# A change to a kernel

A Trainium2 kernel in raw Bass. Each change is traced through the code before it is run; then its result is given, and at the end why.

## The inputs

From the reference program:

~~~python
kernel_name = 'mk_adaln_d1_jaxref_r8_7e6d00'
_drawn_inputs = setup_inputs
def setup_inputs(seed: int=0):
    np.random.seed(seed)
    _w = jnp.asarray
    def _L0_attn_setup():
        import jax, jax.numpy as jnp
        import numpy as np
        B, S, D = (8, 256, 128)
        EPS = 1e-07
        def _loc_weights(steps):
            idx = jnp.arange(steps)
            location = jnp.abs(idx[None, :] - idx[:, None]).astype(jnp.float32)
            lw = 1.0 / (location + EPS) * (location != 0).astype(jnp.float32)
            return lw
        key = jax.random.key(seed)
        kx, kw = jax.random.split(key)
        x = jax.random.normal(kx, (B, S, D), dtype=jnp.float32)
        limit = float(np.sqrt(6.0 / (D + D)))
        W = jax.random.uniform(kw, (D, D), dtype=jnp.float32, minval=-limit, maxval=limit)
        b = jnp.zeros((D,), dtype=jnp.float32)
        return {'x': x, 'W': W, 'b': b}
    _L0_attn_in = _L0_attn_setup()
    def _L0_ffn_setup():
        import jax, jax.numpy as jnp
        import numpy as np
        D_MODEL, D_FF, N_EXPERTS, TOP_K = (128, 512, 8, 2)
        BATCH, SEQ = (2, 256)
        key = jax.random.key(seed)
        ks = jax.random.split(key, 10)
        s = 0.02
        return {'x': jax.random.normal(ks[0], (BATCH, SEQ, D_MODEL), jnp.float32), 'Wg': jax.random.normal(ks[1], (D_MODEL, N_EXPERTS), jnp.float32) * s, 'W1': jax.random.normal(ks[2], (N_EXPERTS, D_MODEL, D_FF), jnp.float32) * s, 'b1': jnp.zeros((N_EXPERTS, D_FF), jnp.float32), 'W2': jax.random.normal(ks[3], (N_EXPERTS, D_FF, D_MODEL), jnp.float32) * s, 'b2': jnp.zeros((N_EXPERTS, D_MODEL), jnp.float32), 'Ws1': jax.random.normal(ks[4], (D_MODEL, D_FF), jnp.float32) * s, 'bs1': jnp.zeros((D_FF,), jnp.float32), 'Ws2': jax.random.normal(ks[5], (D_FF, D_MODEL), jnp.float32) * s, 'bs2': jnp.zeros((D_MODEL,), jnp.float32)}
    _L0_ffn_in = _L0_ffn_setup()
    _L0_c = _w((lambda *s: np.random.randn(*s).astype(np.float32) * 0.05)(8, 128))
    _L0_wmod = _w((lambda *s: np.random.randn(*s).astype(np.float32) * 0.05)(128, 6 * 128) * 128 ** (-0.5))
    _d = {'L0_attn_x': _L0_attn_in['x'], 'L0_attn_W': _L0_attn_in['W'], 'L0_attn_b': _L0_attn_in['b'], 'L0_ffn_Wg': _L0_ffn_in['Wg'], 'L0_ffn_W1': _L0_ffn_in['W1'], 'L0_ffn_b1': _L0_ffn_in['b1'], 'L0_ffn_W2': _L0_ffn_in['W2'], 'L0_ffn_b2': _L0_ffn_in['b2'], 'L0_ffn_Ws1': _L0_ffn_in['Ws1'], 'L0_ffn_bs1': _L0_ffn_in['bs1'], 'L0_ffn_Ws2': _L0_ffn_in['Ws2'], 'L0_ffn_bs2': _L0_ffn_in['bs2'], 'L0_c': _L0_c, 'L0_wmod': _L0_wmod}
    _x0 = _d['L0_attn_x']
    _d['L0_attn_x'] = jax.random.normal(jax.random.fold_in(jax.random.key(seed), 1), (8, 1024, 128), dtype=_x0.dtype)
    del _x0
    return _d
def setup_inputs(seed=0):
    import zlib
    import numpy as np
    out = dict(_drawn_inputs(seed))
    spreads = {'L0_attn_b': (0.0, 0.8),
     'L0_ffn_b1': (0.0, 0.8),
     'L0_ffn_b2': (0.0, 0.462),
     'L0_ffn_bs1': (0.0, 0.8),
     'L0_ffn_bs2': (0.0, 0.336)}
    factors = {'L0_attn_W': 8.0,
     'L0_ffn_Wg': 2.872,
     'L0_ffn_W1': 5.207,
     'L0_ffn_W2': 4.073,
     'L0_ffn_Ws1': 3.706,
     'L0_ffn_Ws2': 2.849}
    for name, (base, spread) in spreads.items():
        noise = np.random.default_rng([zlib.crc32(name.encode()), seed]).standard_normal(out[name].shape)
        drawn = base * np.exp(spread * noise) if base else spread * noise
        out[name] = jnp.asarray(drawn.astype(out[name].dtype))
    for name, factor in factors.items():
        out[name] = (out[name] * factor).astype(out[name].dtype)
    return out
~~~

## The kernel

This version passes the check below. Parts that the changes do not touch are left out, as marked.

~~~python
from contextlib import ExitStack
import numpy as np
import concourse.bass as bass
from concourse import mybir
F32 = mybir.dt.float32
F32R = mybir.dt.float32r
I32 = mybir.dt.int32
U32 = mybir.dt.uint32
ALU = mybir.AluOpType
ACT = mybir.ActivationFunctionType
AX = mybir.AxisListType
P = 128
B, S, D = 8, 1024, 128
G = S // P
T = B * S
E, F = 8, 512
# ... lines 17 to 20 left out
SMALL = 256
K = TILE // P
# ... lines 23 to 27 left out
SPARE = E * REGION
# ... lines 29 to 34 left out
EPS_ATT = 1e-7
EPS_LN = 1e-5
# ... lines 37 to 41 left out
AHEAD = 2 + (B - 2) // 2
# ... lines 43 to 55 left out
class Chain:
    def __init__(self, eng, sem, start):
        self.eng, self.sem, self.start, self.n = eng, sem, start, 0
    def __call__(self, ins, wait=True):
        ins.then_inc(self.sem, 1)
        self.n += 1
        if wait:
            self.eng.wait_ge(self.sem, self.now())
    def now(self):
        return self.start + self.n
def adaln_moe(nc, x, c_t, wmod, w_att, b_att, wg, packs, out):
    with ExitStack() as ctx:
        def sb(name, shape, dt=F32):
            return ctx.enter_context(nc.sbuf_tensor(name, shape, dt))
        def ps(name, shape):
            return ctx.enter_context(nc.psum_tensor(name, shape, F32))
        def sem(name):
            return ctx.enter_context(nc.semaphore(name))
# ... lines 74 to 80 stand in the diff
        minus_half = sb("minus_half", [P, B * G])
        expert_no = sb("expert_no", [P, G, E])
# ... lines 83 to 94 left out
        mod = sb("mod", [P, B, 5, D])
# ... lines 96 to 102 left out
        shift = sb("shift", [P, B * G])
        stats2 = sb("stats2", [P, G, 6])
# ... lines 105 to 115 stand in the diff
        normal = [a.rearrange("p (g d) -> p g d", g=G) for a in
                  (w_ring[:, PACK:PACK + NORMAL], w_ring[:, PACK + NORMAL:PACK + 2 * NORMAL], rows_all[:, 0:NORMAL])]
        work = sb("work", [P, 4 * S + 2 * G * ROW])
        prob = work[:, 0:4 * S].rearrange("p (t s) -> p t s", t=4)
        att_gate = work[:, 4 * S:5 * S].rearrange("p (b d) -> p b d", b=B)
        silu_b = work[:, 5 * S:6 * S].rearrange("p (b q) -> p b q", b=B)
        h_hi, h_lo, q_hi, q_lo = ([sb(f"{n}{i}", [D, S], F32R) for i in range(2)] for n in ("h_hi", "h_lo", "q_hi", "q_lo"))
        watt_hi = sb("watt_hi", [D, D], F32R)
        watt_lo = sb("watt_lo", [D, D], F32R)
        den = sb("den", [P, G])
        rden = sb("rden", [P, G])
        row_1 = sb("row_1", [P, G, ROW])
        last_1 = work[:, 4 * S:4 * S + G * ROW].rearrange("p (g r) -> p g r", g=G)
        last_2 = work[:, 4 * S + G * ROW:4 * S + 2 * G * ROW].rearrange("p (g r) -> p g r", g=G)
# ... lines 130 to 164 left out
        rows_1, rows_2 = (row_1, last_1), (row_2, last_2)
# ... lines 166 to 175 left out
        score = ps("score", [P, 4, 512])
        value = ps("value", [P, 3, 512])
# ... lines 178 to 185 stand in the diff
        shared_loaded = sem("shared_loaded")
        const_ready = sem("const_ready")
# ... lines 188 to 193 left out
        last_step = sem("last_step")
# ... lines 195 to 203 left out
        ln1_pool_step = sem("ln1_pool_step")
        ln1_rstd = sem("ln1_rstd")
# ... lines 206 to 211 stand in the diff
        h_hi_ready = sem("h_hi_ready")
        h_split = sem("h_split")
# ... lines 214 to 217 left out
        qt_ready = sem("qt_ready")
        score_ready = sem("score_ready")
# ... lines 220 to 233 stand in the diff
        ln2_h = sem("ln2_h")
        second_rows = sem("second_rows")
        last_second = sem("last_second")
        h2t_ps_ready = sem("h2t_ps_ready")
# ... lines 238 to 245 left out
        rank_used = sem("rank_used")
        carried = sem("carried")
        slots_ready = sem("slots_ready")
        scattered = [sem(f"scattered{i}") for i in range(2)]
# ... lines 250 to 285 left out
        def wait(eng, on, count):
            if not isinstance(count, int) or count > 0:
                eng.wait_ge(on, count)
        def exists(b):
            return not isinstance(b, int) or 0 <= b < B
# ... lines 291 to 293 left out
        def wait_alone(eng, *waits):
            for on, v in waits:
                wait(eng, on, v)
                if not isinstance(v, int):
                    eng.sem_inc(places_passed, 1)
        @block.sync
        def _(sp):
# ... lines 301 to 315 left out
            for e in range(E):
                at = sp.value_load(pad_at[0:1, e:e + 1], min_val=0, max_val=SPARE - SMALL)
# ... lines 318 to 323 left out
            for par in range(2):
                sp.wait_ge(scattered[par], 16 * 2 * G * B // 2)
# ... lines 326 to 345 left out
            def store(i):
                b, half = fin_parts[i]
                sp.wait_ge(fin_ready, i + 1)
                at = slice(0, G) if half is None else slice(half * K, half * K + K)
                sp.dma_start(out_v[b, :, at.start * D:at.stop * D],
                             res[:, b * G + at.start:b * G + at.stop, :].rearrange("p g d -> p (g d)")).then_inc(stored, 16)
# ... lines 352 to 360 left out
        def _(pool):
            def rstd_1(b0, b1):
                pool.wait_ge(ln1_moments, b1)
                rs = rstd[:, b0 * G:b1 * G]
                nc.gpsimd.tensor_scalar(rs, moments[:, b0 * G:b1 * G, 1], EPS_LN, None, ALU.add).then_inc(ln1_pool_step, b1 - b0)
                pool.wait_ge(ln1_pool_step, b1)
                nc.gpsimd.tensor_tensor(rs, rs, minus_half[:, 0:(b1 - b0) * G], ALU.pow).then_inc(ln1_rstd, b1 - b0)
            step = Chain(pool, const_step, 0)
            nc.gpsimd.iota(lw_mask[:, :].rearrange("p (g q) -> p g q", q=P), pattern=[[1, 2 * G - 1], [G, P]],
# ... lines 370 to 381 stand in the diff
            step(nc.gpsimd.memset(ones[:, :], 1.0), wait=False)
            for rows in normal:
                step(nc.gpsimd.memset(rows[:, :, D:D + 1], 1.0), wait=False)
            pool.wait_ge(const_step, step.now())
            rstd_1(0, 1)
            step(nc.gpsimd.memset(carry[:, :], 0.0), wait=False)
            step(nc.gpsimd.memset(sums[:, :, :, :], 0.0), wait=False)
            for sums_of in prefix:
                step(nc.gpsimd.memset(sums_of[:, 0:G // 2, :], 0.0), wait=False)
            step(nc.gpsimd.iota(expert_no[:, :, :], pattern=[[0, G], [1, E]], base=0, channel_multiplier=0,
                                allow_small_or_imprecise_dtypes=True), wait=False)
            step(nc.gpsimd.iota(token_no[:, :], pattern=[[1, G]], base=0, channel_multiplier=G,
                                allow_small_or_imprecise_dtypes=True), wait=False)
            step(nc.gpsimd.iota(region_at[:, :], pattern=[[REGION, E]], base=0, channel_multiplier=0,
                                allow_small_or_imprecise_dtypes=True), wait=False)
            step(nc.gpsimd.iota(tile_no[:, :, :], pattern=[[1, LARGE_TILES], [0, E]], base=0, channel_multiplier=0,
                                allow_small_or_imprecise_dtypes=True), wait=False)
            step(nc.gpsimd.iota(pad_rows[:, :, D:D + 1].bitcast(I32), pattern=[[0, SMALL // P]], base=NOWHERE, channel_multiplier=0))
            nc.gpsimd.tensor_copy(carry[0:1, :], region_at[0:1, :]).then_inc(const_ready, 1)
            def modulation(b0, b1, start):
                pool.wait_ge(mod_evac, 2 * b1)
                step = Chain(pool, mod_step, start)
                for at in (0, 2):
                    shift_, scale = (mod[:, b0:b1, at + i, :] for i in range(2))
                    gate = att_gate[:, b0:b1, :] if at == 0 else mod[:, b0:b1, 4, :]
                    sz = half_sign[:, b0:b1, :]
                    step(nc.gpsimd.tensor_scalar(scale, scale, 1.0, None, ALU.add), wait=False)
                    step(nc.gpsimd.tensor_scalar(sz, gate, 0.0, -0.5, ALU.is_ge, ALU.add))
                    step(nc.gpsimd.tensor_tensor(gate, gate, sz, ALU.mult))
                    step(nc.gpsimd.tensor_scalar(gate, gate, 0.125, 4.0, ALU.max, ALU.mult))
                    step(nc.gpsimd.tensor_tensor(gate, gate, sz, ALU.mult))
                    if at == 0:
                        step(nc.gpsimd.tensor_tensor(scale, scale, gate, ALU.mult), wait=False)
                        step(nc.gpsimd.tensor_tensor(shift_, shift_, gate, ALU.mult))
                return start + step.n
            def add_shift(b):
                pool.wait_ge(ln1_xhat, b + 1)
# ... lines 419 to 438 stand in the diff
                                             (rows_1, rows_2)[k][b % 2][:, g, :], None).then_inc(scattered[b % 2], 16)
# ... lines 440 to 486 stand in the diff
                par, n = pos % RING, FRONT + CYCLE * i + pos
                if rows_of(pos) == TILE:
# ... lines 489 to 504 left out
        def _(act):
# ... lines 506 to 511 left out
            nc.scalar.activation(silu[:, :], c_sb[:, :], ACT.Exp, scale=-1.0).then_inc(silu_exp, 1)
            act.wait_ge(distance_ready, 1)
            nc.scalar.activation(lw[:, :], lw_mask[:, :], ACT.Abs).then_inc(distance_abs, 1)
            def modulation(n0, n1):
                for n in range(n0, n1):
                    act.wait_ge(mod_ps_ready, n + 1)
                    if n % 2 == 0:
                        nc.scalar.activation(att_gate[:, n // 2, :], value[:, n % 3, 2 * D:3 * D], ACT.Copy)
                        nc.scalar.activation(mod[:, n // 2, 0:2, :].rearrange("p m d -> p (m d)"),
                                             value[:, n % 3, 0:2 * D], ACT.Copy).then_inc(mod_evac, 1)
                    else:
                        nc.scalar.activation(mod[:, n // 2, 2:5, :].rearrange("p m d -> p (m d)"),
                                             value[:, n % 3, 0:3 * D], ACT.Copy).then_inc(mod_evac, 1)
# ... lines 525 to 531 stand in the diff
                                               scale=rstd[:, at:at + 1], bias=shift[:, at:at + 1])
                if g1 == G:
                    ins.then_inc(ln1_xhat, 1)
            def transposed(b, par, half, bank=misc[:, :]):
                wait_alone(act, (ht_ps_ready, 2 * b + half + 1))
                at = slice(half * 512, half * 512 + 512)
                nc.scalar.activation(h_f[half], bank, ACT.Identity,
                                     scale=mod_col[:, 2, bass.ds(b, 1)], bias=mod_col[:, 0, bass.ds(b, 1)]).then_inc(ht_ready, 1)
                act.wait_ge(ht_ready, 2 * b + half + 1)
                nc.scalar.activation(h_hi[par][:, at], h_f[half], ACT.Copy).then_inc(h_hi_ready, 1)
# ... lines 542 to 545 left out
            def weights(b, t):
                act.wait_ge(score_used, G * b + t + 1)
                nc.scalar.activation(prob[:, t % 4, :], prob[:, t % 4, :], ACT.Tanh).then_inc(tanh_done, 1)
                act.wait_ge(tanh_done, G * b + t + 1)
                nc.scalar.activation(prob[:, t % 4, :], prob[:, t % 4, :], ACT.Exp).then_inc(exp_done, 1)
            def second_copy(b):
                act.wait_ge(ln2_h, b + 1)
                nc.scalar.activation(rows_2[b % 2][:, :, 0:D], rows_1[b % 2][:, :, 0:D], ACT.Copy).then_inc(second_rows, 1)
            def stage_h2t(b, half, bank=misc[:, :]):
                act.wait_ge(h2t_ps_ready, 2 * b + half + 1)
                nc.scalar.activation(h2_t[:, b * S + half * 512:b * S + half * 512 + 512], bank, ACT.Identity,
                                     scale=mod_col[:, 3, b:b + 1], bias=mod_col[:, 1, b:b + 1]).then_inc(h2t_staged, 1)
            def gap_exponent(b):
                act.wait_ge(gap_ready, b + 1)
                nc.scalar.activation(gap_e[:, :], gap[:, :], ACT.Exp).then_inc(gap_exp, 1)
            def batch(b, par):
# ... lines 562 to 568 left out
                if exists(b - 2):
                    gap_exponent(b - 2)
# ... lines 571 to 575 left out
                if exists(b + 1):
                    transposed(b + 1, 1 - par, 1)
                weights(b, 2)
                if exists(b + 1):
# ... lines 580 to 583 left out
                if exists(b + 1):
                    queries(b + 1, 1 - par, 1)
                for part in ahead_2[1:2]:
                    normalise(b + 2, *part)
# ... lines 588 to 601 stand in the diff
                if b == 0:
                    normalise(b + 2)
# ... lines 604 to 614 left out
            def split_x(n, par, src):
                wait(act, up_ready, HALVES * (n - 1))
                rows = src.shape[-1]
                nc.scalar.activation(xt_hi[par][:, 0:rows], src, ACT.Copy).then_inc(x_hi_ready, 1)
# ... lines 619 to 628 left out
            def shared_rows(n):
                return h2_t[:, n * TILE:(n + 1) * TILE]
            act.wait_ge(shared_loaded, 16)
# ... lines 632 to 646 stand in the diff
            split_x(4, 0, shared_rows(4))
            relu(3, w_shared, 1)
            split_x(5, 1, shared_rows(5))
            gap_exponent(B - 1)
            act.wait_ge(h2t_staged, 2 * B)
            for n in range(4, FRONT):
                if 5 < n + 1 < FRONT:
                    split_x(n + 1, (n + 1) % 2, shared_rows(n + 1))
# ... lines 655 to 659 left out
            def expert_x(i, pos):
                act.wait_ge(xt_ps_ready, CYCLE * i + pos + 1)
                split_x(FRONT + CYCLE * i + pos, pos % 2, xt_ps[:, 0:rows_of(pos)])
# ... lines 663 to 695 left out
        def _(dve):
# ... lines 697 to 709 left out
            def shift_1(b0, b1):
                dve.wait_ge(ln1_rstd, b1)
                nc.vector.scalar_tensor_tensor(out=shift[:, b0 * G:b1 * G], in0=moments[:, b0 * G:b1 * G, 0], scalar=-1.0,
                                               in1=rstd[:, b0 * G:b1 * G], op0=ALU.mult, op1=ALU.mult).then_inc(ln1_ready, b1 - b0)
            def moments_2(b):
                moments_of(b, stats2, moments2, ln2_step, ln2_moments, (att_added, b + 1))
# ... lines 716 to 721 left out
            nc.vector.tensor_copy(silu_b[:, :, :], silu[:, :].rearrange("p (b o) -> p b o", o=1).to_broadcast([P, B, P])).then_inc(silu_ready, 1)
# ... lines 723 to 730 left out
            def location_weights(t):
                at = slice((G - 1 - t) * P, (G - t) * P)
                lw_chain(nc.vector.reciprocal(lw[:, at], lw[:, at]))
                lw_chain(nc.vector.scalar_tensor_tensor(out=lw[:, at], in0=lw_mask[:, at], scalar=0.0, in1=lw[:, at], op0=ALU.not_equal, op1=ALU.mult))
            def split_h(b, par, half):
                at = slice(half * 512, half * 512 + 512)
                dve.wait_ge(h_hi_ready, 2 * b + half + 1)
                nc.vector.tensor_tensor(h_lo[par][:, at], h_f[half], h_hi[par][:, at].bitcast(F32), ALU.subtract).then_inc(h_split, 1)
            def split_q(b, par, half, bank=misc[:, :]):
                at = slice(half * 512, half * 512 + 512)
                dve.wait_ge(q_hi_ready, 2 * b + half + 1)
                nc.vector.scalar_tensor_tensor(out=q_lo[par][:, at], in0=bank, scalar=batt_sb[:, 0:1], in1=q_hi[par][:, at].bitcast(F32),
                                               op0=ALU.add, op1=ALU.subtract).then_inc(qt_ready, 1)
            half_w = lw[:, (G - 1) * P:(G - 1) * P + S // 2], lw[:, (G - 1) * P + S // 2:(G - 1) * P + S]
            lw_chain(nc.vector.reciprocal(half_w[0], half_w[0]))
            dve.wait_ge(watt_hi_ready, 1)
            nc.vector.tensor_tensor(watt_lo[:, :], watt_sb[:, :], watt_hi[:, :].bitcast(F32), ALU.subtract).then_inc(watt_split, 1)
# ... lines 748 to 750 left out
            for half in range(2):
                split_q(0, 0, half, score[:, 2 + half, :])
# ... lines 753 to 764 stand in the diff
                ins.then_inc(ln2_xhat, 1)
            def weigh(b, t):
                if isinstance(b, int) and b == 0 and t > 0:
                    location_weights(t)
                dve.wait_ge(score_ready, G * b + t + 1)
                wait(dve, value_step, G * b + t - 3)
# ... lines 771 to 799 stand in the diff
                nc.vector.tensor_copy(logits[:, :, :].rearrange("p g e -> p (g e)"), misc[:, 0:G * E]).then_inc(logits_ready, 1)
                wait_alone(dve, (logits_ready, b + 1))
# ... lines 802 to 808 left out
                nc.vector.tensor_tensor(gap[:, :], top_v[:, :, 1], top_v[:, :, 0], ALU.subtract).then_inc(gap_ready, 1)
                return step
            def count_chosen(b, step):
                dve.wait_ge(route_step, step.now())
                step(nc.vector.tensor_copy(top_f[:, :, :], top_i[:, :, :]))
                step(nc.vector.tensor_tensor(hot_1[:, :, :], expert_no[:, :, :], top_f[:, :, 0:1].to_broadcast([P, G, E]), ALU.is_equal), wait=False)
                step(nc.vector.tensor_tensor(hot_2[:, :, :], expert_no[:, :, :], top_f[:, :, 1:2].to_broadcast([P, G, E]), ALU.is_equal))
                own = slice(G // 2, G // 2 + G)
                step(nc.vector.tensor_tensor(prefix[0][:, own, :], hot_1[:, :, :], hot_2[:, :, :], ALU.add))
                wait(dve, rank_ps_ready, b)
                for i in range(3):
                    to, by = prefix[1 - i % 2] if i < 2 else prefix[2], slice(G // 2 - 2 ** i, G // 2 + G - 2 ** i)
# ... lines 821 to 825 left out
            def take_ranks(b):
                dve.wait_ge(rank_ps_ready, b + 1)
                rank = misc[:, 0:E].rearrange("p (o e) -> p o e", o=1).to_broadcast([P, G, E])
                nc.vector.tensor_tensor(place[:, :, :], earlier[:, 0:G, :], rank, ALU.add).then_inc(rank_used, 1)
                nc.vector.tensor_tensor(carry[:, :], carry[:, :], earlier[:, G, :], ALU.add).then_inc(carried, 1)
            def assign(b):
                first_rows, other_rows = rows_1[b % 2], rows_2[b % 2]
                step = Chain(dve, route_step, ROUTE * b + CHOOSE)
                dve.wait_ge(rank_used, b + 1)
                dve.wait_ge(carried, b + 1)
                step(nc.vector.tensor_tensor(hot_1[:, :, :], hot_1[:, :, :], place[:, :, :], ALU.mult), wait=False)
                step(nc.vector.tensor_tensor(hot_2[:, :, :], hot_2[:, :, :], place[:, :, :], ALU.mult))
                step(nc.vector.tensor_reduce(slot_f[:, 0, :], hot_1[:, :, :], AX.X, ALU.add), wait=False)
                step(nc.vector.tensor_reduce(slot_f[:, 1, :], hot_2[:, :, :], AX.X, ALU.add))
                dve.wait_ge(gap_exp, b + 1)
                step(nc.vector.tensor_scalar(gap_1[:, :], gap_e[:, :], 1.0, None, ALU.add))
                step(nc.vector.reciprocal(w_first[:, :], gap_1[:, :]))
                step(nc.vector.tensor_tensor(w_second[:, :], w_first[:, :], gap_e[:, :], ALU.mult))
                dve.wait_ge(ln2_h, b + 1)
                step(nc.vector.tensor_copy(slot[b % 2][:, :, :], slot_f[:, :, :]), wait=False)
                step(nc.vector.tensor_copy(first_rows[:, :, D + 1], w_first[:, :]), wait=False)
                step(nc.vector.tensor_copy(other_rows[:, :, D + 1], w_second[:, :]), wait=False)
                step(nc.vector.tensor_copy(first_rows[:, :, D].bitcast(I32), token_no[:, :]), wait=False)
                step(nc.vector.tensor_scalar(other_rows[:, :, D].bitcast(I32), token_no[:, :], float(T), None, ALU.add))
                nc.vector.tensor_scalar(token_no[:, :], token_no[:, :], float(S), None, ALU.add).then_inc(slots_ready, 1)
                dve.wait_ge(slots_ready, b + 1)
                assert CHOOSE + step.n == ROUTE, step.n
            def split_x(n, par, src):
                dve.wait_ge(x_hi_ready, n + 1)
                rows = src.shape[-1]
                nc.vector.tensor_tensor(xt_lo[par][:, 0:rows], src, xt_hi[par][:, 0:rows].bitcast(F32), ALU.subtract).then_inc(x_split, 1)
            def split_w(m, par, w):
                dve.wait_ge(w_hi_ready, m + 1)
                nc.vector.tensor_tensor(w1_lo[par], w[:, 0:F], w1_hi[par].bitcast(F32), ALU.subtract).then_inc(w_split, 1)
            def batch(b, par):
                weigh(b, 0)
                if exists(b - 2):
# ... lines 863 to 865 left out
                if b == 1:
                    moments_1(AHEAD)
                    shift_1(3, AHEAD)
                weigh(b, 1)
                if exists(b - 2):
# ... lines 871 to 904 stand in the diff
                    moments_1(AHEAD + 2)
# ... lines 906 to 932 stand in the diff
                step(nc.vector.tensor_tensor(last_xhat[:, :, :], last_xhat[:, :, :], scale, ALU.mult))
                nc.vector.tensor_tensor(last_1[:, :, 0:D], last_xhat[:, :, :], shift_, ALU.add).then_inc(ln2_h, 1)
                nc.vector.tensor_tensor(last_2[:, :, 0:D], last_xhat[:, :, :], shift_, ALU.add).then_inc(last_second, 1)
            batches(dve, batch)
            def shared(n):
                par, half = n % 2, n % 2
                dve.wait_ge(down_ready, n + 1)
                step = Chain(dve, y_step, 2 * n)
                bias = w_shared[:, B2_AT:PACK].rearrange("p (o d) -> p o d", o=1).to_broadcast([P, K, D])
                step(nc.vector.tensor_tensor(tile_y[par][:, :, :], yacc[par].rearrange("p (k d) -> p k d", k=K), bias, ALU.add))
                gate = mod[:, n // 2:n // 2 + 1, 4, :].to_broadcast([P, K, D])
                step(nc.vector.tensor_tensor(tile_y[par][:, :, :], tile_y[par][:, :, :], gate, ALU.mult))
                r = res[:, (n // 2) * G + K * half:(n // 2) * G + K * half + K, :]
# ... lines 946 to 955 stand in the diff
            split_x(3, 1, shared_rows(3))
            last_rows()
            count_chosen(B - 1, choose(B - 1))
            split_x(4, 0, shared_rows(4))
            shared(1)
            take_ranks(B - 1)
            shared(2)
            dve.wait_ge(total_ps_ready, 1)
            step = Chain(dve, table_step, 0)
            step(nc.vector.tensor_tensor(count[:, :], misc[:, 0:E], region_at[:, :], ALU.subtract))
            nc.vector.tensor_tensor(pad_at[:, :], count[:, :], region_at[:, :], ALU.add).then_inc(counted, 1)
            assign(B - 1)
            split_x(5, 1, shared_rows(5))
            shared(3)
            own, before_ = slice(E // 2, E // 2 + E), slice(E // 2 - 1, E // 2 + E - 1)
# ... lines 971 to 994 left out
            step(nc.vector.tensor_scalar(ends[:, own], ends[:, own], float(LARGE_TILES), None, ALU.min), wait=False)
# ... lines 996 to 999 left out
            step(nc.vector.scalar_tensor_tensor(out=row_at[:, 0:E], in0=rest[:, :], scalar=float(TILE), in1=region_at[:, :],
                                                op0=ALU.mult, op1=ALU.add), wait=False)
# ... lines 1002 to 1091 left out
            def add_last_shared(i):
# ... lines 1093 to 1100 left out
                nc.vector.tensor_tensor(z1, yacc[(i + 2) % RING].rearrange("p (k d) -> p k d", k=K), gate, ALU.mult).then_inc(y_evac, 1)
# ... lines 1102 to 1123 left out
        def _(pe):
# ... lines 1125 to 1141 left out
            def transpose_h(b, half, bank=misc):
# ... lines 1143 to 1145 left out
                if exists(b - 3):
                    pe.wait_ge(rank_used if half else logits_ready, b - 2)
                misc_rows(normal[b % 3], half, bank).then_inc(ht_ps_ready, 1)
# ... lines 1149 to 1153 left out
            def queries(b, par, half, bank=misc):
                pe.wait_ge(h_split, 2 * b + 1 + half)
                if bank is misc:
                    pe.wait_ge(ht_ready if not half else qt_ready, 2 * b + 2 - half)
                at = slice(half * 512, half * 512 + 512)
                product(bank[:, :], (watt_hi[:, :], watt_lo[:, :]), (h_hi[par][:, at], h_lo[par][:, at])).then_inc(qt_ps_ready, 1)
            def scores(b, par, t):
                if t == 0:
                    pe.wait_ge(qt_ready, 2 * b + 2)
                wait(pe, score_used, G * b + t - 1)
                keys = slice(t * P, (t + 1) * P)
                for half in range(2):
                    at = slice(half * 512, half * 512 + 512)
# ... lines 1167 to 1173 stand in the diff
                    c0 = (s % 3) * (D + 1)
                    ins = nc.tensor.matmul(value[:, s // 3, c0:c0 + D + 1], prob[:, t % 4, s * P:(s + 1) * P], normal[b % 3][:, t, :],
                                           start=(t == 0 and s % 3 == 0), stop=(t == G - 1), skip_group_check=True)
                ins.then_inc(value_step, 1)
            def transpose_h2(b, half, bank=misc, rows=xhat2):
                pe.wait_ge(ln2_xhat, b + 1)
                if half and bank is misc:
                    pe.wait_ge(h2t_staged, 2 * b + 1)
                misc_rows(rows, half, bank).then_inc(h2t_ps_ready, 1)
            def gate_logits(b):
                pe.wait_ge(h2t_staged, 2 * b + 2)
                for g in range(G):
                    ins = nc.tensor.matmul(misc[:, g * E:(g + 1) * E], h2_t[:, b * S + g * P:b * S + (g + 1) * P], wg_sb[:, :], start=True, stop=True)
                ins.then_inc(logits_ps_ready, 1)
            def ranks(b):
                pe.wait_ge(chosen_ready, b + 1)
                nc.tensor.matmul(misc[:, 0:E], before[:, :], earlier[:, G, :], start=True, stop=False)
                nc.tensor.matmul(misc[:, 0:E], ones[:, :], carry[:, :], start=False, stop=True).then_inc(rank_ps_ready, 1)
            def batch(b, par):
# ... lines 1193 to 1202 left out
                if exists(b - 2):
                    if exists(b + 1):
                        pe.wait_ge(ht_ready, 2 * b + 3)
                    ranks(b - 2)
# ... lines 1207 to 1212 left out
                if exists(b + 1):
# ... lines 1214 to 1218 left out
                if exists(b + 1):
                    queries(b + 1, 1 - par, 0)
                scores(b, par, 4)
                values(b, par, 1)
# ... lines 1223 to 1243 stand in the diff
            modulation(0, 4)
            pe.wait_ge(watt_split, 1)
# ... lines 1246 to 1250 left out
            def up(n, m, x_par, w_par, rows=TILE, first=False):
                pe.wait_ge(w_split, m + 1)
                pe.wait_ge(x_split, n + 1)
                for c in range(C):
                    if not first and c % PART == 0:
                        pe.wait_ge(hidden_ready, HALVES * (n - 1) + c // PART + 1)
                    at = slice(c * P, (c + 1) * P)
                    ins = product(score[:, c, 0:rows], (w1_hi[w_par][:, at], w1_lo[w_par][:, at]),
# ... lines 1259 to 1276 left out
            def shared_up(n):
                up(n, 0, n % 2, 0, first=(n == 0))
# ... lines 1279 to 1286 stand in the diff
            pe.wait_ge(rank_used, B - 1)
            transpose_h2(B - 1, 0, misc, last_xhat)
            transpose_h2(B - 1, 1, xt_ps, last_xhat)
            shared_up(2)
            gate_logits(B - 1)
            shared_up(3)
            shared_down(2)
            ranks(B - 1)
# ... lines 1295 to 1366 left out
~~~

## The check

Each version is built for the chip and then run in the instruction-level simulator with its race detector on. The run must end, and the outputs must be finite and agree with the reference within bounds. A version can fail by a data race, a semaphore race, a deadlock, NaN or inf, wrong values, a read of memory that it has not written, or a refusal by the build. The simulator fills memory that was never written with NaN and refuses most reads of bytes that still belong to an earlier tile.

## Change 1, to the kernel above

~~~diff
--- before.py
+++ after.py
@@ -74,7 +74,6 @@
         rows_x = nc.dram_tensor("rows_x", [X_ROWS, ROW], F32).ap()
         rows_z = nc.dram_tensor("rows_z", [Z_ROWS, D], F32).ap()
         ident = sb("ident", [P, P])
-        offdiag = sb("offdiag", [P, P])
         before = sb("before", [P, P])
         ones = sb("ones", [P, P])
         lw = sb("lw", [P, (2 * G - 1) * P])
@@ -105,11 +104,11 @@
         moments2 = sb("moments2", [P, G, 2])
         rstd2 = sb("rstd2", [P, G])
         NORMAL, ROWS = G * (D + 1), G * ROW
-        rows_all = sb("rows_all", [P, NORMAL + S + ROWS + S])
+        rows_all = sb("rows_all", [P, NORMAL + S + ROWS + NORMAL])
         last_xhat = rows_all[:, 0:S].rearrange("p (g d) -> p g d", g=G)
         xhat2 = rows_all[:, NORMAL:NORMAL + S].rearrange("p (g d) -> p g d", g=G)
         row_2 = rows_all[:, NORMAL + S:NORMAL + S + ROWS].rearrange("p (g r) -> p g r", g=G)
-        attended = rows_all[:, NORMAL + S + ROWS:NORMAL + S + ROWS + S].rearrange("p (g d) -> p g d", g=G)
+        others = rows_all[:, NORMAL + S + ROWS:NORMAL + S + ROWS + NORMAL].rearrange("p (g d) -> p g d", g=G)
         w_exp = [w_ring[:, i * PACK:(i + 1) * PACK] for i in range(RING)]
         w_exp += [rows_all[:, i * PACK:(i + 1) * PACK] for i in range(CYCLE - RING)]
         half_sign = xhat2
@@ -178,8 +177,6 @@
         misc = ps("misc", [P, 512])
         yacc = [value[:, 0, :], value[:, 1, :], misc[:, :]]
         xt_ps = value[:, 2, :]
-        def value_at(s):
-            return value[:, s // 3, (s % 3) * (D + 1):(s % 3) * (D + 1) + D]
         cond_loaded = sem("cond_loaded")
         small_loaded = sem("small_loaded")
         x_in = [sem(f"x_in{i}") for i in range(3)]
@@ -206,6 +203,7 @@
         ln1_ready = sem("ln1_ready")
         ln1_xhat = sem("ln1_xhat")
         shift_added = sem("shift_added")
+        att_scaled = sem("att_scaled")
         att_added = sem("att_added")
         ht_ps_ready = sem("ht_ps_ready")
         ht_ready = sem("ht_ready")
@@ -220,14 +218,12 @@
         score_used = sem("score_used")
         tanh_done = sem("tanh_done")
         exp_done = sem("exp_done")
-        prob_ready = sem("prob_ready")
         value_step = sem("value_step")
         value_used = sem("value_used")
         att_step = sem("att_step")
         rden_ready = sem("rden_ready")
         ln2_step = sem("ln2_step")
         ln2_moments = sem("ln2_moments")
-        ln2_pool_step = sem("ln2_pool_step")
         ln2_rstd = sem("ln2_rstd")
         ln2_xhat = sem("ln2_xhat")
         ln2_mod_step = sem("ln2_mod_step")
@@ -370,12 +366,9 @@
                            base=-(G - 1), channel_multiplier=-G, allow_small_or_imprecise_dtypes=True).then_inc(distance_ready, 1)
             step(nc.gpsimd.memset(minus_half[:, :], -0.5), wait=False)
             step(nc.gpsimd.memset(ident[:, :], 0.0), wait=False)
-            step(nc.gpsimd.memset(offdiag[:, :], 1.0), wait=False)
             step(nc.gpsimd.memset(before[:, :], 1.0), wait=False)
             step(nc.gpsimd.memset(pad_rows[:, :, :], 0.0))
             step(nc.gpsimd.affine_select(out=ident[:, :], in_=ident[:, :], compare_op=ALU.not_equal, fill=1.0,
-                                         base=0, pattern=[[-1, P]], channel_multiplier=1), wait=False)
-            step(nc.gpsimd.affine_select(out=offdiag[:, :], in_=offdiag[:, :], compare_op=ALU.not_equal, fill=0.0,
                                          base=0, pattern=[[-1, P]], channel_multiplier=1), wait=False)
             step(nc.gpsimd.affine_select(out=before[:, :], in_=before[:, :], compare_op=ALU.is_gt, fill=0.0,
                                          base=0, pattern=[[1, P]], channel_multiplier=-1), wait=False)
@@ -419,20 +412,18 @@
                 r = res[:, b * G:b * G + G, :]
                 nc.gpsimd.tensor_tensor(r, r, mod[:, b:b + 1, 0, :].to_broadcast([P, G, D]), ALU.add).then_inc(shift_added, 1)
             def rstd_2(b):
-                wait_alone(pool, (ln2_moments, b + 1))
-                nc.gpsimd.tensor_scalar(rstd2[:, :], moments2[:, :, 1], EPS_LN, None, ALU.add).then_inc(ln2_pool_step, 1)
-                pool.wait_ge(ln2_pool_step, b + 1)
-                nc.gpsimd.tensor_tensor(rstd2[:, :], rstd2[:, :], minus_half[:, 0:G], ALU.pow).then_inc(ln2_rstd, 1)
+                pool.wait_ge(ln2_moments, b + 1)
+                nc.gpsimd.tensor_scalar(rstd2[:, :], moments2[:, :, 1], EPS_LN, -0.5, ALU.add, ALU.pow).then_inc(ln2_rstd, 1)
             def expert_rows(b):
                 pool.wait_ge(ln2_xhat, b + 1)
-                pool.wait_ge(h2t_ps_ready, 2 * b + 2)
                 wait(pool, scattered[b % 2], 16 * 2 * G * (b // 2))
                 wait(pool, second_rows, b - 1)
                 scale = mod[:, b:b + 1, 3, :].to_broadcast([P, G, D])
                 shift_ = mod[:, b:b + 1, 2, :].to_broadcast([P, G, D])
-                nc.gpsimd.tensor_tensor(xhat2[:, :, :], xhat2[:, :, :], scale, ALU.mult).then_inc(ln2_mod_step, 1)
+                to = rows_1[b % 2][:, :, 0:D]
+                nc.gpsimd.tensor_tensor(to, xhat2[:, :, :], scale, ALU.mult).then_inc(ln2_mod_step, 1)
                 pool.wait_ge(ln2_mod_step, b + 1)
-                nc.gpsimd.tensor_tensor(rows_1[b % 2][:, :, 0:D], xhat2[:, :, :], shift_, ALU.add).then_inc(ln2_h, 1)
+                nc.gpsimd.tensor_tensor(to, to, shift_, ALU.add).then_inc(ln2_h, 1)
             def scatter(b, m):
                 k, g = m // G, m % G
                 nc.gpsimd.indirect_dma_start(rows_x[:, :], bass.IndirectOffsetOnAxis(ap=slot[b % 2][:, k, g:g + 1], axis=0),
@@ -440,47 +431,45 @@
             def scatter_step(b, m, at):
                 pool.wait_ge(score_used, at + 1)
                 scatter(b, m)
-                if b % 2:
-                    pool.wait_ge(prob_ready, at)
                 scatter(b, m + 1)
-            LATE = 3
+            SOON = 3
             def batch(b, par):
-                if exists(b - 2):
-                    expert_rows(b - 2)
                 if b == 0:
                     rstd_1(2, 3)
                     modulation(2, B, done)
                     rstd_1(3, AHEAD)
-                if exists(b + 1):
-                    add_shift(b + 1)
-                if exists(b - 3):
-                    for i in range(LATE):
-                        scatter_step(b - 3, 2 * (G - LATE + i), G * b + 1 + i)
-                if exists(b - 1):
-                    rstd_2(b - 1)
+                    add_shift(1)
                 if b == 1:
                     rstd_1(AHEAD, B)
+                if exists(b - 3):
+                    for i in range(SOON, G):
+                        if 2 * i == G:
+                            pool.wait_ge(second_rows, b - 2)
+                        scatter_step(b - 3, 2 * i, G * b + (i - SOON) * 3 // (G - SOON))
                 if exists(b - 2):
-                    wait_alone(pool, (slots_ready, b - 1))
-                    for i in range(G - LATE):
-                        if 2 * i == G:
-                            wait_alone(pool, (second_rows, b - 1))
-                        scatter_step(b - 2, 2 * i, G * b + LATE + i)
+                    pool.wait_ge(slots_ready, b - 1)
+                    for i in range(SOON if b < B - 1 else G // 2):
+                        scatter_step(b - 2, 2 * i, G * b + 3 + i)
+                if 0 < b < B - 1:
+                    add_shift(b + 1)
+                    rstd_2(b - 1)
+                    expert_rows(b - 1)
+                if b == B - 1:
+                    rstd_2(b - 1)
             rstd_1(1, 2)
             done = modulation(0, 1, 0)
             add_shift(0)
             done = modulation(1, 2, done)
             batches(pool, batch)
-            expert_rows(B - 2)
-            for i in range(LATE):
-                scatter(B - 3, 2 * (G - LATE + i))
-                scatter(B - 3, 2 * (G - LATE + i) + 1)
+            pool.wait_ge(second_rows, B - 2)
+            for m in range(G, 2 * G):
+                scatter(B - 3, m)
             rstd_2(B - 1)
             for b, second, copies in ((B - 2, second_rows, B - 1), (B - 1, last_second, 1)):
-                wait_alone(pool, (slots_ready, b + 1))
+                pool.wait_ge(slots_ready, b + 1)
                 for m in range(G):
                     scatter(b, m)
-                wait_alone(pool, (second, copies))
+                pool.wait_ge(second, copies)
                 for m in range(G, 2 * G):
                     scatter(b, m)
             def send(i, pos, paced=True):
@@ -525,7 +514,7 @@
             def normalise(b, g0=0, g1=G):
                 if g0 == 0:
                     act.wait_ge(ln1_ready, b + 1)
-                    wait(act, value_step, G * (b - 2))
+                    wait(act, value_used, b - 2)
                 for g in range(g0, g1):
                     at = b * G + g
                     ins = nc.scalar.activation(normal[b % 3][:, g, 0:D], res[:, at, :], ACT.Identity,
@@ -588,14 +577,18 @@
                 weights(b, 4)
                 if exists(b - 2):
                     second_copy(b - 2)
+                if b == B - 1:
+                    stage_h2t(b - 1, 0)
                 weights(b, 5)
                 if exists(b - 1):
-                    stage_h2t(b - 1, 0)
+                    stage_h2t(b - 1, 1 if b == B - 1 else 0)
                 for part in ahead_2[2:3]:
                     normalise(b + 2, *part)
                 weights(b, 6)
-                if exists(b - 1):
+                if exists(b - 1) and b < B - 1:
                     stage_h2t(b - 1, 1)
+                if b == B - 1:
+                    second_copy(b - 1)
                 for part in ahead_2[3:4]:
                     normalise(b + 2, *part)
                 weights(b, 7)
@@ -632,15 +625,14 @@
             act.wait_ge(h2t_staged, 2 * B - 2)
             split_w(0, w_shared)
             split_x(0, 0, shared_rows(0))
+            gap_exponent(B - 2)
             act.wait_ge(score_ready, G * B)
             split_x(1, 1, shared_rows(1))
-            gap_exponent(B - 2)
             act.wait_ge(value_step, G * B)
             relu(0, w_shared, 0)
             split_x(2, 0, shared_rows(2))
             relu(1, w_shared, 1)
             split_x(3, 1, shared_rows(3))
-            second_copy(B - 2)
             stage_h2t(B - 1, 0)
             stage_h2t(B - 1, 1, xt_ps)
             relu(2, w_shared, 0)
@@ -753,12 +745,12 @@
             at = slice((G - 1) * P, (G - 1) * P + S)
             lw_chain(nc.vector.scalar_tensor_tensor(out=lw[:, at], in0=lw_mask[:, at], scalar=0.0, in1=lw[:, at], op0=ALU.not_equal, op1=ALU.mult))
             dve.wait_ge(const_ready, 1)
-            nc.vector.memset(den[:, :], 0.0)
             shift_1(1, 2)
             def normalise_2(b, to=xhat2):
                 dve.wait_ge(ln2_rstd, b + 1)
                 if to is xhat2:
                     wait(dve, ln2_h, b)
+                    wait(dve, h2t_ps_ready, 2 * b)
                 for g in range(G):
                     ins = nc.vector.tensor_scalar(to[:, g, :], res[:, bass.ds(b * G + g, 1), :].rearrange("p o d -> p (o d)"),
                                                   moments2[:, g, 0:1], rstd2[:, g:g + 1], ALU.subtract, ALU.mult)
@@ -771,29 +763,28 @@
                 at = (G - 1 - t) * P
                 nc.vector.tensor_tensor(prob[:, t % 4, :].rearrange("p (h n) -> p h n", h=2), score[:, 2 * (t % 2):2 * (t % 2) + 2, :],
                                         lw[:, at:at + S].rearrange("p (h n) -> p h n", h=2), ALU.mult).then_inc(score_used, 1)
-            def clear_diagonal(b, t):
-                dve.wait_ge(exp_done, G * b + t + 1)
-                own = prob[:, t % 4, t * P:(t + 1) * P]
-                nc.vector.tensor_tensor(own, own, offdiag[:, :], ALU.mult).then_inc(prob_ready, 1)
             def attend(b):
                 dve.wait_ge(value_step, G * b + G)
-                step = Chain(dve, att_step, b)
                 for i in range(3):
                     n = min(3, G - 3 * i)
-                    col = value[:, i, 0:n * (D + 1)].rearrange("p (s d) -> p s d", d=D + 1)[:, :, D]
-                    ins = nc.vector.tensor_scalar(den[:, 3 * i:3 * i + n], col, EPS_ATT, None, ALU.add)
-                step(ins)
+                    sums_of = value[:, i, 0:n * (D + 1)].rearrange("p (s d) -> p s d", d=D + 1)
+                    ins = nc.vector.tensor_tensor(others[:, 3 * i:3 * i + n, :], sums_of, normal[b % 3][:, 3 * i:3 * i + n, :], ALU.subtract)
+                ins.then_inc(value_used, 1)
+            def scale_attended(b):
+                dve.wait_ge(value_used, b + 1)
+                step = Chain(dve, att_step, b)
+                step(nc.vector.tensor_scalar(den[:, :], others[:, :, D], EPS_ATT, None, ALU.add))
                 nc.vector.reciprocal(rden[:, :], den[:, :]).then_inc(rden_ready, 1)
                 dve.wait_ge(rden_ready, b + 1)
+                for g in range(G):
+                    ins = nc.vector.scalar_tensor_tensor(out=others[:, g, 0:D], in0=others[:, g, 0:D], scalar=rden[:, g:g + 1], in1=mod[:, b, 1, :],
+                                                         op0=ALU.mult, op1=ALU.mult)
+                ins.then_inc(att_scaled, 1)
+            def add_attended(b):
+                dve.wait_ge(att_scaled, b + 1)
                 dve.wait_ge(shift_added, b + 1)
-                for g in range(G):
-                    ins = nc.vector.scalar_tensor_tensor(out=attended[:, g, :], in0=value_at(g), scalar=rden[:, g:g + 1], in1=mod[:, b, 1, :],
-                                                         op0=ALU.mult, op1=ALU.mult)
-                ins.then_inc(value_used, 1)
-            def add_attended(b):
-                dve.wait_ge(value_used, b + 1)
                 r = res[:, b * G:b * G + G, :]
-                nc.vector.tensor_tensor(r, r, attended[:, :, :], ALU.add).then_inc(att_added, 1)
+                nc.vector.tensor_tensor(r, r, others[:, :, 0:D], ALU.add).then_inc(att_added, 1)
             def choose(b):
                 dve.wait_ge(logits_ps_ready, b + 1)
                 step = Chain(dve, route_step, ROUTE * b)
@@ -871,34 +862,35 @@
                     take_ranks(b - 2)
                 if exists(b - 1):
                     attend(b - 1)
-                clear_diagonal(b, 0)
                 weigh(b, 2)
+                if exists(b - 1):
+                    scale_attended(b - 1)
                 if exists(b + 1):
                     split_h(b + 1, 1 - par, 0)
-                clear_diagonal(b, 1)
                 weigh(b, 3)
                 if exists(b + 1):
                     split_h(b + 1, 1 - par, 1)
-                if exists(b - 1):
-                    add_attended(b - 1)
-                    moments_2(b - 1)
+                if exists(b - 2):
+                    assign(b - 2)
                 if exists(b + 1):
                     split_q(b + 1, 1 - par, 0)
                 if b == 0:
                     moments_1(3)
                 if b == 1:
                     moments_1(AHEAD + 1)
-                clear_diagonal(b, 2)
                 weigh(b, 4)
-                if exists(b - 2):
-                    assign(b - 2)
+                if exists(b - 1):
+                    add_attended(b - 1)
+                    moments_2(b - 1)
                 if exists(b + 1):
                     split_q(b + 1, 1 - par, 1)
-                clear_diagonal(b, 3)
+                if b == B - 1:
+                    normalise_2(b - 1)
                 weigh(b, 5)
-                clear_diagonal(b, 4)
-                if exists(b - 1):
+                if 0 < b < B - 1:
                     normalise_2(b - 1)
+                if b == B - 1:
+                    rows_before_last()
                 if b == 0:
                     moments_1(4)
                 if b == 1:
@@ -906,27 +898,35 @@
                 if b == 0:
                     shift_1(2, 3)
                 weigh(b, 6)
-                clear_diagonal(b, 5)
                 weigh(b, 7)
-                clear_diagonal(b, 6)
                 if b == 1:
                     shift_1(AHEAD, B)
-                clear_diagonal(b, G - 1)
                 if not exists(b + 1):
                     split_w(0, 0, w_shared)
                     split_x(0, 0, shared_rows(0))
-                    split_x(1, 1, shared_rows(1))
                 if exists(b - 1):
                     route_chain[b - 1] = choose(b - 1)
             route_chain = {}
             def shared_rows(n):
                 return h2_t[:, n * TILE:(n + 1) * TILE]
+            def rows_before_last():
+                b = B - 2
+                dve.wait_ge(ln2_xhat, b + 1)
+                dve.wait_ge(scattered[b % 2], 16 * 2 * G * (b // 2))
+                dve.wait_ge(second_rows, b - 1)
+                step = Chain(dve, last_step, 0)
+                to = rows_1[b % 2][:, :, 0:D]
+                scale = mod[:, b:b + 1, 3, :].to_broadcast([P, G, D])
+                shift_ = mod[:, b:b + 1, 2, :].to_broadcast([P, G, D])
+                step(nc.vector.tensor_tensor(to, xhat2[:, :, :], scale, ALU.mult))
+                dve.wait_ge(ln2_h, b)
+                nc.vector.tensor_tensor(to, to, shift_, ALU.add).then_inc(ln2_h, 1)
             def last_rows():
                 dve.wait_ge(ln2_xhat, B)
                 dve.wait_ge(h2t_ps_ready, 2 * B)
                 dve.wait_ge(score_ready, G * B)
                 dve.wait_ge(scattered[1], 16 * 2 * G * (B // 2 - 1))
-                step = Chain(dve, last_step, 0)
+                step = Chain(dve, last_step, 1)
                 scale = mod[:, B - 1:B, 3, :].to_broadcast([P, G, D])
                 shift_ = mod[:, B - 1:B, 2, :].to_broadcast([P, G, D])
                 dve.wait_ge(ln2_h, B - 1)
@@ -946,10 +946,12 @@
                 nc.vector.tensor_tensor(r, r, tile_y[par][:, :, :], ALU.add).then_inc(y_evac, 1)
             count_chosen(B - 2, route_chain[B - 2])
             attend(B - 1)
+            split_x(1, 1, shared_rows(1))
+            take_ranks(B - 2)
+            assign(B - 2)
+            scale_attended(B - 1)
             add_attended(B - 1)
             moments_2(B - 1)
-            take_ranks(B - 2)
-            assign(B - 2)
             normalise_2(B - 1, last_xhat)
             split_x(2, 0, shared_rows(2))
             shared(0)
@@ -1167,7 +1169,7 @@
                     ins = product(score[:, 2 * (t % 2) + half, :], (h_hi[par][:, keys], h_lo[par][:, keys]), (q_hi[par][:, at], q_lo[par][:, at]))
                 ins.then_inc(score_ready, 1)
             def values(b, par, t):
-                pe.wait_ge(prob_ready, G * b + t + 1)
+                pe.wait_ge(exp_done, G * b + t + 1)
                 if t == 0:
                     wait(pe, value_used, b)
                 for s in range(G):
@@ -1223,21 +1225,25 @@
                 if exists(b + 1):
                     queries(b + 1, 1 - par, 1)
                 scores(b, par, 5)
+                if b == B - 1:
+                    pe.wait_ge(rank_used, b - 1)
+                    transpose_h2(b - 1, 0)
                 values(b, par, 2)
+                if b == B - 1:
+                    transpose_h2(b - 1, 1)
                 scores(b, par, 6)
                 values(b, par, 3)
-                if exists(b - 1):
-                    if exists(b + 1):
-                        pe.wait_ge(qt_ready, 2 * b + 4)
-                    else:
-                        pe.wait_ge(rank_used, b - 1)
+                if 0 < b < B - 1:
+                    pe.wait_ge(qt_ready, 2 * b + 4)
                     transpose_h2(b - 1, 0)
+                elif b == B - 1:
+                    gate_logits(b - 1)
                 values(b, par, 4)
-                if exists(b - 1):
+                if 0 < b < B - 1:
                     transpose_h2(b - 1, 1)
                 scores(b, par, 7)
                 values(b, par, 5)
-                if exists(b - 1):
+                if 0 < b < B - 1:
                     gate_logits(b - 1)
             for half in range(2):
                 transpose_h(0, half, score[:, half, :])
@@ -1279,8 +1285,8 @@
             def shared_down(n):
                 down(n, w_shared, n % 2, first=(n < 2))
             shared_up(0)
+            ranks(B - 2)
             shared_up(1)
-            ranks(B - 2)
             pe.wait_ge(value_used, B)
             shared_down(0)
             shared_down(1)
~~~

### Trace

1. The hunks in order.
- `offdiag` goes; `attended` (S wide) becomes `others` (NORMAL wide) in `rows_all`; `value_at` goes.
- Semaphores: `att_scaled` is new; `prob_ready` and `ln2_pool_step` go.
- Pool setup: the `offdiag` memset and affine_select go.
- `rstd_2` becomes one add/pow `tensor_scalar`. `expert_rows` writes straight to `rows_1` and drops its `h2t_ps_ready` wait. `scatter_step` drops `prob_ready`.
- Pool `batch` is reordered: scatters first, then `add_shift`, `rstd_2` and `expert_rows`. `LATE` becomes `SOON`, and the tail changes.
- ACT: `normalise` waits on `value_used`; `stage_h2t`, `second_copy` and `gap_exponent` move.
- DVE: `clear_diagonal` goes. `attend` subtracts `normal` from the PSUM sums, `scale_attended` is new, `add_attended`, `assign` and `normalise_2` move, and `rows_before_last` is new.
- PE: `values` waits on `exp_done`; in the last batch `transpose_h2` and `gate_logits` come earlier; `ranks(B - 2)` moves.

2. Space. `offdiag` frees 512 bytes a partition. NORMAL = 8*129 = 1032 against S = 1024, so `rows_all` grows by 32 bytes. SBUF use falls overall.

3. Is the result the same with no cleared diagonal? The mask sets the weight at distance 0 to zero, so the product is 0, tanh gives 0 and exp gives 1. The value sum then holds exactly one extra `normal` row of the token itself, and its ones column one extra 1.0. `sums_of - normal[b % 3]` removes both, and `den` takes column D of `others` plus EPS_ATT. The algebra holds. The operands are one PSUM input, one SBUF input and an fp32 SBUF output, which VectorE may take.

4. Life of `normal[b % 3]`. `attend(b - 1)` now reads it on DVE, while ACT `normalise(b + 2)` rewrites the same slot. ACT waits `value_used, b`, and `attend(b - 1)` raises `value_used` to b with its last subtract. The access is ordered. The place of the first `ahead_2` part among the ACT lines is left out, so whether that wait can stall ACT cannot be read here.

5. `xhat2` in a middle trip, b = 4. `normalise_2(3)` waits `ln2_rstd` 4, `ln2_h` 3 and `h2t_ps_ready` 6. `ln2_h` 3 means `expert_rows(2)` finished reading, and `h2t_ps_ready` 6 means both transposes of batch 2 finished. The removed pool wait on `h2t_ps_ready` guarded the in-place multiply of `xhat2`, and the multiply no longer writes there.

6. `rows_1` and `slot` reuse, b = 4. `expert_rows(3)` needs `scattered[1]` at 256*1, all of batch 1. Pool batch 3 issued i = 0..2 of batch 1, and pool batch 4 issues i = 3..7 before reaching `expert_rows(3)`. The wait can be met. `assign(3)` waits `ln2_h` 4, which lies behind it.

7. Pool against DVE in that same middle trip. The pool scatters of batch 2 are `scatter_step(b - 2, 2 * i, G * b + 3 + i)` for i = 0..2, with `pool.wait_ge(score_used, at + 1)`: values 36, 37, 38. `score_used` rises once per `weigh`, so 38 = 8*4 + 6 needs `weigh(4, 5)`. DVE issues `weigh(b, 5)` and only then `normalise_2(b - 1)` under `if 0 < b < B - 1`. Pool therefore gets through to `rstd_2(3)`, raises `ln2_rstd` to 4, and DVE proceeds. `slots_ready` 3 comes from `assign(2)` after `weigh(4, 3)`. No cycle exists in the middle.

8. First trips. b = 0: pool issues `add_shift(1)`, with no scatter and no `rstd_2`. b = 1: `add_shift(2)`, `rstd_2(0)`, `expert_rows(0)`; DVE runs `add_attended(0)` and `moments_2(0)` after `weigh(1, 4)`, then `normalise_2(0)` after `weigh(1, 5)`. Pool has no scatter wait in front of `rstd_2(0)`.

9. Last trip, b = 7, pool side. The batch 4 scatters use at = 56 + (i - 3)*3//5, giving 56, 56, 57, 57, 58, so waits up to 59; `second_rows` 5 comes from `second_copy(4)` in ACT batch 6. Then `slots_ready` 6 comes from `assign(5)`, after `weigh(7, 3)`. Next is `range(SOON if b < B - 1 else G // 2)`, four trips: at = 59, 60, 61, 62, so waits for `score_used` 60, 61, 62, 63. Only after this loop does `if b == B - 1: rstd_2(b - 1)` stand.

10. Last trip, DVE side. The order is `weigh(b, 4)`, `add_attended(6)`, `moments_2(6)`, then `if b == B - 1: normalise_2(b - 1)`, and only then `weigh(b, 5)`. After `weigh(7, 4)`, `score_used` is 56 + 5 = 61. `normalise_2(6)` begins with `dve.wait_ge(ln2_rstd, b + 1)`, a wait for 7.

11. Who brings `ln2_rstd` to 7? Each `rstd_2` increments it once. `rstd_2(0)` to `rstd_2(5)` in pool batches 1 to 6 give 6. The seventh is `rstd_2(6)`, behind the loop of step 9. Pool passes i = 0 (60) and i = 1 (61), then stops at i = 2 on 62. The 62nd increment belongs to `weigh(7, 5)`, which sits behind DVE's wait. Both queues issue in program order, so neither can reach past its wait.

12. Could another engine break the cycle? `score_used` is incremented only on the `weigh` multiply; ACT and PE merely wait on it. No other printed line increments `ln2_rstd`. `batches` is left out, but `scattered[b % 2]` and `rows_1[b % 2]` index Python lists, so b is a Python integer, and the b = 7 branches on both engines are written for this trip. The cycle does not depend on timing.

13. Remaining places, briefly. `rows_before_last` reads `mod` before its `ln2_h` wait, but `ln2_rstd` 7 from pool already follows the completed modulation chain. `last_step` goes 0 to 1 there, and `last_rows` starts its chain at 1. `second_copy(6)` waits `ln2_h` 7, raised before `weigh(7, 6)`. No earlier data hazard appears in these lines.

14. Weighing. The single fault found is the cross-wait in batch 7: pool needs `score_used` 62 before `rstd_2(6)`, and DVE needs `rstd_2(6)` before the `weigh` that gives 62. It is certain on every schedule, and nothing met earlier in the printed lines produces wrong data. The forecast is a deadlock.

Verdict before the run: it deadlocks (chance of passing: 3 in 100).

### Result

The version was refused by the build.

~~~text
AssertionError: tensor_scalar on nc.gpsimd: op0=add and op1=pow must each be one of bypass, add, subtract, mult, max, min, is_equal, is_gt, is_ge, is_le, is_lt, the Pool engine's TENSOR_SCALAR op set (neuron-cc: NCC_IXCG966 "Instruction engine check failed (Pool)"; a bit-vector op pair is a Vector-engine-only form there, NCC_IBIR766). not_equal and the bit-vector ops run on nc.vector.tensor_scalar; divide, pow, mod and abs_max on neither engine's tensor_scalar
  line 463, in _: batches(pool, batch)
  line 289, in batches: batch(b, b % 2)
  line 455, in batch: rstd_2(b - 1)
  line 416, in rstd_2: nc.gpsimd.tensor_scalar(rstd2[:, :], moments2[:, :, 1], EPS_LN, -0.5, ALU.add, ALU.pow).then_inc(ln2_rstd, 1)
~~~

## Trying a fix

The build refuses `rstd_2(b - 1)`, first reached in pool batch 1: the fused `nc.gpsimd.tensor_scalar(..., ALU.add, ALU.pow)` carries op1=pow, outside Pool's TENSOR_SCALAR set. The change set this off by folding two instructions into one and dropping `ln2_pool_step`. A repair must keep `add` in tensor_scalar and can take the power through `tensor_tensor` with `minus_half`, as `rstd_1` does, with a completion wait or an explicit drain between them because the second reads the first's `rstd2`. VectorE's tensor_scalar is no alternative, since the message rules out pow there too. No other printed Pool tensor_scalar uses pow. The refusal also hides step 11's cross-wait: pool needs `score_used` 62 before `rstd_2(6)`, while DVE needs its result before `weigh(7, 5)`. Moving `rstd_2(6)` ahead of batch 5's scatters removes that cycle.

~~~diff
--- before.py
+++ after.py
@@ -225,4 +225,5 @@
         ln2_step = sem("ln2_step")
         ln2_moments = sem("ln2_moments")
+        ln2_pool_step = sem("ln2_pool_step")
         ln2_rstd = sem("ln2_rstd")
         ln2_xhat = sem("ln2_xhat")
@@ -414,5 +415,7 @@
             def rstd_2(b):
                 pool.wait_ge(ln2_moments, b + 1)
-                nc.gpsimd.tensor_scalar(rstd2[:, :], moments2[:, :, 1], EPS_LN, -0.5, ALU.add, ALU.pow).then_inc(ln2_rstd, 1)
+                nc.gpsimd.tensor_scalar(rstd2[:, :], moments2[:, :, 1], EPS_LN, None, ALU.add).then_inc(ln2_pool_step, 1)
+                pool.wait_ge(ln2_pool_step, b + 1)
+                nc.gpsimd.tensor_tensor(rstd2[:, :], rstd2[:, :], minus_half[:, 0:G], ALU.pow).then_inc(ln2_rstd, 1)
             def expert_rows(b):
                 pool.wait_ge(ln2_xhat, b + 1)
@@ -447,4 +450,6 @@
                             pool.wait_ge(second_rows, b - 2)
                         scatter_step(b - 3, 2 * i, G * b + (i - SOON) * 3 // (G - SOON))
+                if b == B - 1:
+                    rstd_2(b - 1)
                 if exists(b - 2):
                     pool.wait_ge(slots_ready, b - 1)
@@ -455,6 +460,4 @@
                     rstd_2(b - 1)
                     expert_rows(b - 1)
-                if b == B - 1:
-                    rstd_2(b - 1)
             rstd_1(1, 2)
             done = modulation(0, 1, 0)
~~~

The two Pool forms are those of the passing kernel, and `ln2_pool_step` rises once for each of the eight batches. In batch 7 the moved `rstd_2(6)` waits only for `ln2_moments` 7, raised after `weigh(7, 4)`; the scatters before it need `score_used` at most 59. DVE can then reach `weigh(7, 5)`. The semaphore total equals the original's. The main risk is a left-out load into the `normal` slots that does not wait for `attend(7)`, which now reads `normal[1]`. A pass is more likely than not. Chance of passing: 66 in 100.

The patched version deadlocked.

~~~text
DeadlockException: Deadlock detected!
simulate(): machine quiescent with 60 timeline(s) still parked — deadlock:
  core 0 I-1830: parked on SemWait { wait: SyncWait { sync_type: semaphore, id: 156, ant_name: Some("h2t_ps_ready"), wait_mode: sem_ge_imm, wait_value: Some(1), wait_reg: None }, receive_overhead_ns: 8 }
  core 0 I-1831: parked on DeviceAcquire { device: Engine { engine: Activation, component: WAIT_STAGE }, role: OTHER, parts: DeviceParts { mask: 65535, mode: 0 } }
  core 0 I-1832: parked on DeviceAcquire { device: Engine { engine: Activation, component: WAIT_STAGE }, role: OTHER, parts: DeviceParts { mask: 65535, mode: 0 } }
  core 0 I-1834: parked on DeviceAcquire { device: Engine { engine: Activation, component: WAIT_STAGE }, role: OTHER, parts: DeviceParts { mask: 65535, mode: 0 } }
[cut]
~~~

### A second try, on top of the first

The run shows the refusal gone, and an earlier cycle that it hid. ACT I-1830 waits for `h2t_ps_ready` 1, which fits `stage_h2t(0, 0)` in batch 1. PE raises it in `transpose_h2(0, 0)`, which needs `ln2_xhat` 1 from DVE's `normalise_2(0)`, which needs `ln2_rstd` 1. Pool's `rstd_2(0)` stands behind `rstd_1(AHEAD, B)`, a wait for `ln1_moments` 8. The eighth comes from `moments_1(AHEAD + 2)`, batch 7's moments, which DVE issues only after `normalise_2(0)`. The change caused this by moving `rstd_2` below `rstd_1(AHEAD, B)`; the original had them the other way round. Step 8 looked only for scatter waits. The repair moves `rstd_1(AHEAD, B)` to the end of pool batch 1; its printed consumer, `shift_1(AHEAD, B)`, comes after `weigh(1, 7)`.

~~~diff
--- before.py
+++ after.py
@@ -443,6 +443,4 @@
                     rstd_1(3, AHEAD)
                     add_shift(1)
-                if b == 1:
-                    rstd_1(AHEAD, B)
                 if exists(b - 3):
                     for i in range(SOON, G):
@@ -460,4 +458,6 @@
                     rstd_2(b - 1)
                     expert_rows(b - 1)
+                if b == 1:
+                    rstd_1(AHEAD, B)
             rstd_1(1, 2)
             done = modulation(0, 1, 0)
~~~

Pool batch 1 now runs `add_shift(2)`, `rstd_2(0)` and `expert_rows(0)` before it waits for `ln1_moments` 8. DVE gets `ln2_rstd` 1, passes `normalise_2(0)` and issues the last moments, so `rstd_1(5, 8)` follows and `shift_1(AHEAD, B)` is served. All counts stay as they were. Batches 2 to 7 showed no further cycle in the printed lines. Left-out waits on `normal[1]` and unprinted ACT positions remain the risk. Chance of passing: 73 in 100.

The patched version passed the check.

The pass confirms that the patched version builds and gets through batch 1; it was not run on a chip. It cures both faults met. Moving `rstd_2(6)` was never tested alone. The fused power is given up, and batch 5's first scatters now wait behind `rstd_2(6)`. "A repair must keep `add` in tensor_scalar" is too strict: the addition could also be a `tensor_tensor` against a constant tensor, or move to VectorE. Calling `moments_1(AHEAD + 2)` the eighth increment guessed at a left-out body.

## Why change 1 failed

Both operations of a Pool `tensor_scalar` must come from the set that the build's message lists. Before the change, `rstd_2` met that rule by taking the power in a `tensor_tensor` against `minus_half`, ordered after the addition by `ln2_pool_step`. The assertion rises while Python emits Pool's instructions, so nothing was simulated in that run.

The second fault falls under another rule. An engine issues its queue in program order, so a wait whose increment needs a later entry of the same queue can never be met. Before the change, `rstd_2(0)` stood in front of `rstd_1(AHEAD, B)`, so DVE got its `ln2_rstd` and could go on to the remaining `moments_1` call. The run of the first patch stopped with ACT waiting for batch 0's first `h2t_ps_ready`, and the second patch, which changes only the place of `rstd_1(AHEAD, B)`, passed. The printed part of the message does not show Pool's or DVE's wait, so those links of the cycle are read from the code.

On a chip. The build refuses this version, so no program exists and nothing reaches a chip.

The trace in hindsight. Step 1 noted the "one add/pow `tensor_scalar`", and no later step tested whether Pool accepts it. The verdict of a deadlock therefore named the wrong failure: the build stopped first. The printed clue was that `rstd_1` and the old `rstd_2` both spent a second instruction and a `minus_half` tensor on `ALU.pow`.

The cross-wait of steps 9 to 11 recounts correctly (61 against 62), but no run reached it: the patched version removes it by placing `rstd_2(6)` before those scatters.

Step 8 is incomplete, and step 14's "single fault found" with it. Step 8 looked for a scatter wait in front of `rstd_2(0)` and passed over `rstd_1(AHEAD, B)`, which also waits. The first patched run deadlocked with ACT at `h2t_ps_ready` 1, far ahead of batch 7, and the patched version, which moves `rstd_1(AHEAD, B)` to the end of Pool's batch 1, passed.

To carry over. When two instructions are fused into one `tensor_scalar`, check each ALU operation against the set that engine accepts for that instruction. An operation that elsewhere in the kernel appears only as a `tensor_tensor` with a constant tensor is a reason to ask before following the semaphores. When a call is moved within a queue, list every wait that now stands in front of it, in the one-off branches of the first trips too.
